# A change to a kernel

A Trainium2 kernel in raw Bass. Each change is traced through the code before it is run; then its result is given, and at the end why.

## The inputs

From the reference program:

~~~python
kernel_name = 'mk_early_fusion_d2_tok_img256_r4_790c99'
~~~

The reference program's inputs, by name, type and shape:

~~~text
x: float32 [64, 64, 64, 4]
txt: float32 [64, 32, 64]
L0_tok_W: float32 [128, 4]
L0_tok_b: float32 [128]
L0_attn_Win: float32 [64, 64]
L0_attn_bin_: float32 [64]
L0_attn_Wout: float32 [64, 64]
L0_attn_bout: float32 [64]
L0_attn_A: float32 [4, 64, 64]
L0_attn_Bm: float32 [4, 64, 64]
L0_attn_Cm: float32 [4, 64, 64]
L0_attn_Dm: float32 [4, 64, 64]
L0_ffn_gate_w: float32 [64, 16]
L0_ffn_gate_b: float32 [16]
L0_ffn_w1: float32 [16, 64, 128]
L0_ffn_b1: float32 [16, 128]
L0_ffn_w2: float32 [16, 128, 64]
L0_ffn_b2: float32 [16, 64]
L0_ffn_gamma: float32 [64]
L0_ffn_beta: float32 [64]
L1_attn_Wq: float32 [64, 512]
L1_attn_bq: float32 [512]
L1_attn_Wk: float32 [64, 512]
L1_attn_bk: float32 [512]
L1_attn_Wv: float32 [64, 512]
L1_attn_bv: float32 [512]
L1_attn_Wu: float32 [512, 64]
L1_attn_bu: float32 [64]
L1_ffn_U_i: float32 [64, 64]
L1_ffn_V_i: float32 [64, 64]
L1_ffn_b_i: float32 [64]
L1_ffn_U_f: float32 [64, 64]
L1_ffn_V_f: float32 [64, 64]
L1_ffn_b_f: float32 [64]
L1_ffn_U_c: float32 [64, 64]
L1_ffn_V_c: float32 [64, 64]
L1_ffn_b_c: float32 [64]
L1_ffn_U_o: float32 [64, 64]
L1_ffn_V_o: float32 [64, 64]
L1_ffn_b_o: float32 [64]
~~~

## The kernel

This version passes the check below. Parts that the changes do not touch are left out, as marked.

~~~python
from contextlib import ExitStack
import concourse.bass as bass
from concourse import mybir
F32 = mybir.dt.float32
F32R = mybir.dt.float32r
BF16 = mybir.dt.bfloat16
ALU = mybir.AluOpType
ACT = mybir.ActivationFunctionType
AX_X = mybir.AxisListType.X
def early_fusion(nc, x, txt, tok_W, tok_b, Win, bin_, Wout, bout, A, Bm, Cm, Dm,
                 gate_w, gate_b, w1, b1, w2, b2, gamma, beta,
                 Wq, bq, Wk, bk, Wv, bv, Wu, bu,
                 U_i, V_i, b_i, U_c, V_c, b_c, U_o, V_o, b_o, out):
    NB, TX, D, NF = x.shape
    TT = txt.shape[1]
    T = TX + TT
    NM = T // 2
    NK = NM // 2
# ... lines 19 to 21 left out
    E, _, F = w1.shape
    NH = Wq.shape[1] // D
    NP = NH // 2
    EPS = 1e-5
    NEG = -1e30
    CH = 8
    NC = NM // CH
    KC = 4
    NJ = NK // KC
    QM = 4
    NQ = NM // QM
    RB = 32
    NR = T // RB
    GA = 16
# ... lines 36 to 38 left out
    with ExitStack() as ctx:
        def sb(name, shape, dt=F32):
            return ctx.enter_context(nc.sbuf_tensor(name, shape, dt))
# ... lines 42 to 45 left out
        UT = sb("UT", [128, NK, 2, D])
        UF = sb("UF", [128, NK, 128])
        Y1 = sb("Y1", [128, NM * D])
        Y2 = sb("Y2", [128, NM * D])
        XC = sb("XC", [128, NM * D])
        BIG = sb("BIG", [128, 32 * D * NF])
# ... lines 52 to 54 left out
        ident = sb("ident", [128, 128])
# ... lines 56 to 75 left out
        st = sb("st", [128, 4, NM])
# ... lines 77 to 81 left out
        w2s = sb("w2s", [F, E, D])
        b2f = sb("b2f", [3 * E, 2, D])
        b2p = sb("b2p", [3 * E, 3, 2 * D], BF16)
        gs = sb("gs", [128, 8, NM])
        sel = sb("sel", [64 + 3 * E, E, F], BF16)
        rev = sb("rev", [128, E])
# ... lines 88 to 93 stand in the diff
        b3 = sb("b3", [128, 3, NP])
        MMs = sb("MMs", [128, 2, 2, D])
        Wus = sb("Wus", [128, NP, D])
        NPt = sb("NPt", [128, NP, D])
        bus = sb("bus", [128, 1])
        am = sb("am", [128, 3, 4, 2 * GA])
# ... lines 100 to 102 left out
        def S(name):
            if name not in sems:
                sems[name] = sem(name)
            return sems[name]
        PS = ctx.enter_context(nc.psum_tensor("PS", [128, 8, 512], F32))
# ... lines 108 to 110 left out
        GP = UF[:, :, :].rearrange("p k c -> p (k c)").bitcast(BF16)
        PSb = PS[:, :, :].bitcast(BF16)
        MO = BIG[:, 0:2 * 512]
# ... lines 114 to 116 left out
        CW = 1024
        Xcen, Xsqr, Xnrm = [t[:, 0:512].rearrange("p (m d) -> p m d", d=D) for t in (XC, Y2, Y1)]
        AO = XD
        XA = BIG[:, 2048:2048 + TOK]
        XAb = XA.rearrange("p (b t) -> p b t", t=T)
        XAc = XA.rearrange("p (b c k a s) -> p c k a s b", c=NC, k=4, a=2, s=2)
# ... lines 123 to 129 stand in the diff
        G3 = 3 * HN
        Tb = LS[:, 0:2 * G3].rearrange("p (a c) -> p a c", a=2)
        TC = LS[:, 2 * G3:2 * G3 + HN]
        Cb = LS[:, 7 * HN:9 * HN].rearrange("p (a c) -> p a c", a=2)
        HC = LS[:, 9 * HN:10 * HN]
        HB = LS[:, 10 * HN:14 * HN].rearrange("p (a c) -> p a c", a=4)
        Ysum = Y1[:, 0:512].rearrange("p (m d) -> p m d", d=D)
        Ygam = Y1[:, 512:1024].rearrange("p (m d) -> p m d", d=D)
        Ynrm = Y1[:, 1024:1536].rearrange("p (m d) -> p m d", d=D)
        Ycen = XC[:, 2048:3072].rearrange("p (r m d) -> p r m d", r=2, d=D)
        Ysqr = Y2[:, 2048:3072].rearrange("p (r m d) -> p r m d", r=2, d=D)
        Xr = BIG[:, :].rearrange("p (m c) -> p m c", c=D * NF)
# ... lines 142 to 145 left out
        def ssm_scale(pool, l, j):
            n = l * NJ + j
            sj = slice(j * KC * 2, (j + 1) * KC * 2)
            pool.wait_ge(S("s_v"), n + 1)
            pool.tensor_tensor(st[:, 3, sj], st[:, 2, sj], mhalf[:, 0:KC * 2], ALU.pow).then_inc(S("s_r"), 1)
            pool.wait_ge(S("s_r"), n + 1)
            pool.tensor_tensor(ssm_cols(UT, j).rearrange("p (a d) -> p a d", d=D),
                               XC[:, j * 512:j * 512 + 512].rearrange("p (a d) -> p a d", d=D),
                               st[:, 3, sj].unsqueeze(2).to_broadcast([128, KC * 2, D]), ALU.mult).then_inc(S("s_un"), 1)
        def ssm_cols(t, j):
            return t[:, j * KC:(j + 1) * KC, :, :].rearrange("p k h d -> p (k h d)")
        def ln_dve(dve, p, src, ready, order=range(NC), between=None):
            def front(i, c):
# ... lines 159 to 161 left out
                dve.tensor_reduce(st[:, 0, sc], src[:, sc, :], AX_X, ALU.add).then_inc(S("ln_s"), 1)
                dve.wait_ge(S("ln_s"), n)
                dve.scalar_tensor_tensor(XC[:, c * 512:c * 512 + 512].rearrange("p (a d) -> p a d", d=D),
                                         st[:, 0, sc].unsqueeze(2).to_broadcast([128, CH, D]), -1.0 / D, src[:, sc, :],
                                         ALU.mult, ALU.add).then_inc(S("ln_c"), 1)
            def back(i, c):
# ... lines 168 to 170 left out
                dve.tensor_reduce(st[:, 2, sc], Y2[:, c * 512:c * 512 + 512].rearrange("p (a d) -> p a d", d=D),
                                  AX_X, ALU.add).then_inc(S("ln_v0"), 1)
                dve.wait_ge(S("ln_v0"), n)
                dve.tensor_scalar(st[:, 2, sc], st[:, 2, sc], 1.0 / D, EPS, ALU.mult, ALU.add).then_inc(S("ln_v"), 1)
# ... lines 175 to 187 left out
        def ln_pool(pool, p, dst, order=range(NC)):
# ... lines 189 to 192 left out
                pool.tensor_tensor(st[:, 3, sc], st[:, 2, sc], mhalf[:, 0:CH], ALU.pow).then_inc(S("ln_r"), 1)
# ... lines 194 to 196 left out
        def ln_no(j, r):
            return 2 * NC + 2 * j + r + 1
        def ln_last(c):
            return 4 * NC + c + 1
        def ln_part(r):
            return slice(r * CH, (r + 1) * CH)
# ... lines 203 to 215 left out
        def xs_pe(pe, lnp, after):
            for c in range(NC):
                pe.wait_ge(S("ln_o"), lnp * NC + c + 1)
                if c >= 2:
                    pe.wait_ge(S("xs_l"), 2 * (c - 1))
# ... lines 221 to 227 left out
        def xs_act(act, after):
            for c in range(NC):
                act.wait_ge(S("xs_tp"), c + 1)
                for a in range(2):
                    act.activation(XDp()[0:64, 4 * c:4 * c + 4, a, :], bank4(4 + c % 2)[64 * a:64 * a + 64], ACT.Copy).then_inc(S("xs_h"), 1)
                after(c)
        def xs_dve(dve, after):
            for c in range(NC):
                for a in range(2):
                    dve.wait_ge(S("xs_h"), 2 * c + a + 1)
                    dve.tensor_copy(XDp()[64:128, 4 * c:4 * c + 4, a, :], bank4(4 + c % 2)[64 * a:64 * a + 64]).then_inc(S("xs_l"), 1)
# ... lines 239 to 245 left out
        UNITS = []
        for r in range(NR):
            for g in range(NB // GA):
                for v in range(1 << r):
                    n = GA >> r
                    UNITS.append((r, r * (NB // GA) + g, GA * g + n * v, n, RB * (r + 1), v == 0, v == (1 << r) - 1))
        JOBS = [0]
# ... lines 253 to 258 stand in the diff
            return 128 if un[0] < 2 else un[4]
        def scores(un):
# ... lines 261 to 267 stand in the diff
            return stat_a(u, k).unsqueeze(3).to_broadcast([128, 2, UNITS[u][3], UNITS[u][4]])
        def next_u(u, us):
            r, G, v = UNITS[u][0], UNITS[u][1], u - first_unit(UNITS[u][1])
            if G + 1 >= NG or first_unit(G + 1) not in us:
                return ()
            return ((0, 1), (v,), ((), (0,), (1,), ())[v] if r == 2 else ())[r]
        block = ctx.enter_context(nc.Block())
        @block.sync
        def _(sp):
# ... lines 277 to 287 left out
            for s in range(2):
                r = slice(64 * s, 64 * s + 64)
# ... lines 290 to 292 left out
            sp.dma_start(binr[:, :], bin_.rearrange("(a n) -> a n", a=1).to_broadcast([128, D])).then_inc(S("ld_bd"), 16)
            sp.dma_start(boutr[:, :], bout.rearrange("(a n) -> a n", a=1).to_broadcast([128, D])).then_inc(S("ld_bd"), 16)
# ... lines 295 to 312 left out
            for t, v, n in ((gbr, gate_b, E), (gam, gamma, D), (bet, beta, D)):
                sp.dma_start(t[:, :], v.rearrange("(a n) -> a n", a=1).to_broadcast([128, n])).then_inc(S("ld_moe"), 16)
            ov = out.rearrange("b (m s) d -> s b m d", s=2)
            with sp.Fori(0, T // 4) as i:
                sp.wait_ge(S("l_out"), 2 * i + 2)
                for h in range(2):
                    sp.dma_start(ov[h, :, bass.ds(2 * i, 2), :], X[64 * h:64 * h + 64, bass.ds(2 * i, 2), :]).then_inc(S("st"), 16)
            sp.wait_ge(S("st"), 16 * 2 * (T // 4))
        @block.gpsimd
        def _(pool):
            done = {}
            def seq(ins, name):
                done[name] = done.get(name, 0) + 1
                ins.then_inc(S(name), 1)
                pool.wait_ge(S(name), done[name])
            seq(pool.memset(bds[:, :, :], 0.0), "bds0")
            seq(pool.memset(ident[:, :], 0.0), "id0")
            seq(pool.affine_select(out=ident[:, :], in_=ident[:, :], compare_op=ALU.not_equal, fill=1.0,
                               base=0, pattern=[[-1, 128]], channel_multiplier=1), "ident")
            seq(pool.memset(o128[:, :], 1.0 / HD), "cst")
            seq(pool.memset(cD[:, :], 1.0 / D), "cst")
            seq(pool.memset(mhalf[:, :], -0.5), "cst")
            seq(pool.memset(WB[:, :, :], 0.0), "cst")
            seq(pool.memset(lnab[:, :, 0], 1.0 / D), "cst")
            seq(pool.memset(lnab[:, :, 1], EPS), "cst")
            seq(pool.memset(lnab[:, L - 1, 0:1], (1.0 + EPS) / D), "cst")
            seq(pool.memset(lnab[:, L - 1, 1:2], EPS * EPS), "cst")
            seq(pool.tensor_copy(identb[:, :], ident[:, :]), "identb")
            seq(pool.memset(sel[:, :, :], 0.0), "sel")
            for g in range(3):
                for r in range(2):
                    seq(pool.affine_select(out=sel[:, :, :], in_=sel[:, :, :], compare_op=ALU.not_equal, fill=1.0,
                                       base=-E * g - 64 * r, pattern=[[-1, E], [0, F]], channel_multiplier=1), "sel")
            seq(pool.memset(mask[:, :], 0.0), "mask")
            seq(pool.memset(valid[:, :], 1.0), "mask")
            for h in range(NP):
                r = slice(RB * h, RB * h + RB)
                seq(pool.affine_select(out=mask[r, :], in_=mask[r, :], compare_op=ALU.is_gt, fill=NEG, base=0,
# ... lines 351 to 356 stand in the diff
            ln_pool(pool, 0, lambda c: halves(X)[:, c % (NC // 2) * CH:(c % (NC // 2) + 1) * CH, c // (NC // 2), :], order=FOLD)
            pool.wait_ge(S("ld_at"), 16 * 8)
            pool.wait_ge(S("ld_ls"), 16 * 12)
            for t, f in ((b3[:, :, :], 1.0 / D), (U3[:, 0:3:2, :], 0.5), (V3[:, 0:3:2, :], 0.25), (V3[:, 1, :], 0.5)):
                seq(pool.tensor_scalar(t, t, f, None, ALU.mult), "wsc")
            pool.wait_ge(S("ld_moe"), 16 * 8)
            seq(pool.memset(b2p[:, :, D:2 * D], 0.0), "b2z")
            for i in range(3):
                seq(pool.tensor_copy(b2p[:, i, 0:D], b2f[:, i % 2, :]), "b2c")
                if i < 2:
                    seq(pool.tensor_tensor(b2f[:, (i + 1) % 2, :], b2f[:, i % 2, :], b2p[:, i, 0:D], ALU.subtract), "b2c")
            pool.wait_ge(S("ln_c"), NC)
            pool.wait_ge(S("ld_bd"), 16 * 8)
            pool.tensor_tensor(H[:, :, :], H[:, :, :], boutr[:, :].unsqueeze(1).to_broadcast([128, NM, D]), ALU.add).then_inc(S("hb"), 1)
            with pool.Fori(0, L) as l:
                for j in range(NJ):
                    ssm_scale(pool, l, j)
            ln_pool(pool, 1, lambda c: X[:, c * CH:(c + 1) * CH, :])
            pool.wait_ge(S("ln_c"), 2 * NC)
            pool.tensor_tensor(H[:, :, :], H[:, :, :], bet[:, :].unsqueeze(1).to_broadcast([128, NM, D]), ALU.add).then_inc(S("hb"), 1)
# ... lines 377 to 398 stand in the diff
            pool.wait_ge(S("ones"), 1)
            def norm(c):
                pool.wait_ge(S("ln_v"), ln_last(c))
                pool.tensor_tensor(st[:, 3, 0:CH], st[:, 2, 0:CH], mhalf[:, 0:CH], ALU.pow).then_inc(S("ln_r"), 1)
                pool.wait_ge(S("ln_r"), ln_last(c))
                pool.tensor_tensor(Xnrm, Xcen, st[:, 3, 0:CH].unsqueeze(2).to_broadcast([128, CH, D]), ALU.mult).then_inc(S("ln_o"), 1)
            norm(0)
            pool.wait_ge(S("ln_o"), ln_last(0))
            pool.wait_ge(S("ao_tp"), NQ)
# ... lines 408 to 412 left out
        def _(act):
# ... lines 414 to 417 left out
            def power(i):
                act.wait_ge(S("p_kry"), i + 1)
                nxt = (Am if i == 0 else (Am2 if i % 2 else Am))
                act.activation(nxt[:, 1, :, :], PS[0:D, 1, 0:L * D].rearrange("p (l m) -> p l m", l=L), ACT.Copy).then_inc(S("p_at"), 1)
            power(0)
# ... lines 423 to 429 left out
            for j in range(NJ):
                act.wait_ge(S("w_tp"), j + 1)
                act.activation(UF[:, j * KC:(j + 1) * KC, :], bank4(4 + j % 2), ACT.Copy).then_inc(S("w_x"), 1)
            for j in range(NJ):
                act.wait_ge(S("s_tp"), j + 1)
                act.activation(UF[:, j * KC:(j + 1) * KC, :], bank4(4 + j % 2), ACT.Copy).then_inc(S("s_uf"), 1)
# ... lines 436 to 458 left out
            for h in range(2):
# ... lines 460 to 462 left out
                act.activation(NPt[r, :, :], PS[r, 6 + h, 2 * D:(2 + NP) * D].rearrange("p (c d) -> p c d", d=D), ACT.Copy).then_inc(S("NPt"), 1)
# ... lines 464 to 468 left out
            def square(j, r):
                act.wait_ge(S("ln_c"), ln_no(j, r))
                act.activation(Ysqr[:, r, :, :], Ycen[:, r, :, :], ACT.Square).then_inc(S("ln_q"), 1)
            def turned(j, a):
                if a == 0:
                    act.wait_ge(S("xs_tp"), NC + j + 1)
                r = slice(64 * a, 64 * a + 64)
                act.activation(XAc[0:64, j, :, a, :, :], PS[r, 7, :].rearrange("p (k s b) -> p k s b", k=4, s=2),
                               ACT.Identity, bias=1.0).then_inc(S("xs_h"), 1)
            def experts(i, first=False):
                for qq in range(2):
                    for e in range(E):
# ... lines 481 to 485 left out
                        if e == 1 and not (first and qq == 0):
                            act.wait_ge(S("m_d"), i * 2 * E + qq * E + 4)
                            act.activation(MO[:, (1 - qq) * 512:(2 - qq) * 512], PS[:, 6, :], ACT.Copy).then_inc(S("m_mo"), 1)
# ... lines 489 to 492 left out
                        if not first and e % 2:
                            if P in (7, 12):
                                square(i - 1, (P - 7) // 5)
                            if P == 14:
                                turned(i - 1, 0)
                                turned(i - 1, 1)
            experts(0, first=True)
            for i in range(1, NC):
# ... lines 501 to 510 stand in the diff
                    act.wait_ge(S("a_s"), first_unit(G - 1))
                act.activation(Ub[G % 2][:, :, 2 * half, :], PS[:, 6, :].rearrange("p (b i) -> p b i", i=RB), ACT.Copy).then_inc(S("u_ev0"), 1)
            def z_out(u):
                r, G, b0, n, w = UNITS[u][0:5]
                o = b0 % GA
                for k in range(n // 4):
# ... lines 517 to 520 left out
                    if G >= 2:
                        act.wait_ge(S("a_o"), G - 1)
                    act.activation(Zs[G % 2][:, o + k:o + n:n // 4, :], PS[:, 4, :].rearrange("p (x c) -> p x c", x=4),
                                   ACT.Copy).then_inc(S("z_ev0"), 1)
            def attend(us):
                for half in range(2):
                    u_out(UNITS[us[0]][1], half)
                for x in range(us[0], us[-1] + DRAIN + 2):
                    if x in us:
                        act.wait_ge(S("a_sub"), x + 1)
                        act.activation(probs(x), probs(x), ACT.Exp).then_inc(S("a_e"), 1)
                    if x - 4 in us and UNITS[x - 4][6]:
                        r, G, b0 = UNITS[x - 4][0:3]
                        b0 = b0 // GA * GA
                        act.wait_ge(S("a_o"), G + 1)
                        act.activation(AO[:, :].rearrange("p (t b) -> p b t", b=NB)[:, b0:b0 + GA, RB * r:RB * r + RB],
                                       PS[:, 6, :].rearrange("p (b i) -> p b i", i=RB), ACT.Identity, bias=bus[:, 0:1]).then_inc(S("o_ev"), 1)
                    if x in us and 0 in next_u(x, us):
                        u_out(UNITS[x][1] + 1, 0)
                    if x - 2 in us:
                        u, W = x - 2, rows(UNITS[x - 2])
                        act.wait_ge(S("a_t"), u + 1)
                        if u >= 2:
                            act.wait_ge(S("a_z"), JOBS[u - 1])
                        act.activation(PT[0:W, u % 2, :, :, :], PS[0:W, 2:4, :].rearrange("p a (x c) -> p a x c", x=4), ACT.Copy).then_inc(S("pt_ev"), 1)
                    if x - 3 in us:
# ... lines 547 to 552 stand in the diff
                act.activation(Xsqr, Xcen, ACT.Square).then_inc(S("ln_q"), 1)
            def copy_x(c, k):
                act.wait_ge(S("x_tp"), 2 * c + k + 1)
                act.activation(XF[0:D, bass.ds(c * CW + k * 512, 512)], PS[0:D, k, :], ACT.Copy).then_inc(S("x_f"), 1)
            def gates(c, u):
                t = 2 * CH * c + u
# ... lines 559 to 584 left out
        def _(dve):
            dve.wait_ge(S("ident"), 1)
            for h in range(2):
                dve.tensor_copy(ii[64 * h:64 * h + 64, :], ident[64 * h:64 * h + 64, 64 * h:64 * h + 64]).then_inc(S("ii"), 1)
# ... lines 589 to 745 left out
            def settle(j, k):
                def step(*ks):
                    return k in ks
                if step(0, 1, 2, 3):
                    q, odd = k // 2, k % 2
                    ps = PS[:, 7, :].rearrange("p (m a d) -> p m a d", a=2, d=D)[:, :, odd, :]
                    y = Ysum[:, q * QM:(q + 1) * QM, :]
                    if odd:
                        dve.wait_ge(S("mo_y"), 4 * j + k)
                        dve.tensor_tensor(y, ps, y, ALU.add).then_inc(S("mo_y"), 1)
                    else:
                        dve.wait_ge(S("mo_tp"), 2 * j + q + 1)
                        dve.tensor_tensor(y, ps, X[:, bass.ds(j * CH + q * QM, QM), :], ALU.add).then_inc(S("mo_y"), 1)
                if step(8):
                    dve.wait_ge(S("f_g"), j + 1)
                    h = H[:, bass.ds(j * CH, CH), :]
                    dve.tensor_tensor(h, h, Ygam, ALU.add).then_inc(S("f_h"), 1)
                    dve.wait_ge(S("f_h"), j + 1)
                r = 0 if k < 8 else 1
                src = H[:, bass.ds(j * CH, CH), :] if r else Ysum
                if step(4, 9):
                    if not r:
                        dve.wait_ge(S("mo_y"), 4 * j + 4)
                    dve.tensor_reduce(st[:, 0, ln_part(r)], src, AX_X, ALU.add).then_inc(S("ln_s"), 1)
                if step(5, 10):
                    dve.wait_ge(S("ln_s"), ln_no(j, r))
                    dve.scalar_tensor_tensor(Ycen[:, r, :, :], st[:, 0, ln_part(r)].unsqueeze(2).to_broadcast([128, CH, D]), -1.0 / D,
                                             src, ALU.mult, ALU.add).then_inc(S("ln_c"), 1)
                if step(6, 11):
                    dve.wait_ge(S("ln_q"), ln_no(j, r))
                    dve.tensor_reduce(st[:, 2, ln_part(r)], Ysqr[:, r, :, :], AX_X, ALU.add).then_inc(S("ln_v0"), 1)
                if step(7, 12):
                    dve.wait_ge(S("ln_v0"), ln_no(j, r))
                    dve.tensor_scalar(st[:, 2, ln_part(r)], st[:, 2, ln_part(r)], 1.0 / D, EPS, ALU.mult, ALU.add).then_inc(S("ln_v"), 1)
                if step(13, 14):
                    a = k - 13
                    r = slice(64 * a, 64 * a + 64)
                    dve.wait_ge(S("xs_h"), 2 * (NC + j) + a + 1)
                    dve.tensor_scalar(XAc[64:128, j, :, a, :, :], PS[r, 7, :].rearrange("p (k s b) -> p k s b", k=4, s=2),
                                      1.0, None, ALU.add).then_inc(S("xs_l"), 1)
            SETTLE = {2: (0, 1), 4: (2, 3), 5: (4,), 6: (5,), 7: (6, 7), 9: (8,), 10: (9,), 11: (10,), 12: (11, 12), 15: (13, 14)}
            def experts(i, first=False):
                for qq in range(2):
                    for e in range(E):
# ... lines 790 to 793 left out
                        dve.tensor_tensor(Hb[:, e % 4, :], PS[:, 4 + e % 2, :], Rb[:, e % 4, :], ALU.mult).then_inc(S("m_h"), 1)
# ... lines 795 to 798 left out
                            gate(1, step - 1)
                        if not first and e % 2:
                            for k in SETTLE.get(step // 2, ()):
                                settle(i - 1, k)
            experts(0, first=True)
# ... lines 804 to 820 stand in the diff
                    dve.wait_ge(S("a_s"), first_unit(G - 1))
                dve.tensor_copy(Ub[G % 2][:, :, 2 * half + 1, :], PS[:, 7, :].rearrange("p (b i) -> p b i", i=RB)).then_inc(S("u_ev1"), 1)
            def z_out(u):
                r, G, b0, n, w = UNITS[u][0:5]
                o = b0 % GA
                for k in range(n // 4):
# ... lines 827 to 830 left out
                    if G >= 2:
                        dve.wait_ge(S("a_o"), G - 1)
                    dve.tensor_copy(Zs[G % 2][:, o + k:o + n:n // 4, :], PS[:, 5, :].rearrange("p (x c) -> p x c", x=4)).then_inc(S("z_ev1"), 1)
            def attend(us):
                for half in range(2):
                    u_out(UNITS[us[0]][1], half)
                for x in range(us[0], us[-1] + DRAIN + 2):
                    if x - 1 in us:
                        u = x - 1
                        dve.wait_ge(S("a_e"), u + 1)
                        dve.tensor_reduce(stat_a(u, 1), probs(u), AX_X, ALU.add).then_inc(S("a_sm"), 1)
                        dve.wait_ge(S("a_sm"), u + 1)
                        if UNITS[u][0] == 0:
                            dve.reciprocal(stat_a(u, 2), stat_a(u, 1)).then_inc(S("a_rc"), 1)
                            dve.wait_ge(S("a_rc"), u + 1)
# ... lines 846 to 851 stand in the diff
                        dve.wait_ge(S("a_mx"), x + 1)
# ... lines 853 to 859 stand in the diff
                        dve.wait_ge(S("a_xt"), u + 1)
                        if u >= 2:
                            dve.wait_ge(S("a_z"), JOBS[u - 1])
                        dve.tensor_copy(XT[0:W, u % 2, :, :], PS[0:W, 7, 0:4 * D].rearrange("p (x d) -> p x d", d=D)).then_inc(S("xt_ev"), 1)
                    if x - 3 in us:
# ... lines 865 to 871 stand in the diff
                    for q in (2 * c, 2 * c + 1):
                        ps = PS[:, 4 + q % 4, :].rearrange("p (m a d) -> p m a d", a=2, d=D)
                        hc = H[:, q * QM:(q + 1) * QM, :]
                        if a == 0:
                            dve.wait_ge(S("ao_tp"), q + 1)
                        else:
                            dve.wait_ge(S("a_h"), 4 * c + q % 2 + 1)
                        dve.tensor_tensor(hc, ps[:, :, a, :], hc, ALU.add).then_inc(S("a_h"), 1)
            def norm(c, k):
                h = H[:, bass.ds(c * CH, CH), :]
                if k == 0:
                    dve.tensor_reduce(st[:, 0, 0:CH], h, AX_X, ALU.add).then_inc(S("ln_s"), 1)
                if k == 1:
                    dve.wait_ge(S("ln_s"), ln_last(c))
                    dve.scalar_tensor_tensor(Xcen, st[:, 0, 0:CH].unsqueeze(2).to_broadcast([128, CH, D]), -1.0 / D, h,
                                             ALU.mult, ALU.add).then_inc(S("ln_c"), 1)
                if k == 2:
                    dve.wait_ge(S("ln_q"), ln_last(c))
                    dve.tensor_reduce(st[:, 2, 0:CH], Xsqr, AX_X, ALU.add).then_inc(S("ln_v0"), 1)
                if k == 3:
                    dve.wait_ge(S("ln_v0"), ln_last(c))
                    dve.tensor_scalar(st[:, 2, 0:CH], st[:, 2, 0:CH], 1.0 / D, EPS, ALU.mult, ALU.add).then_inc(S("ln_v"), 1)
            def cell(i, u, first=False):
# ... lines 895 to 899 left out
                dve.scalar_tensor_tensor(Cb[:, 0, :], tb[:, 0:HN], 1.0, tb[:, HN:2 * HN], ALU.add, ALU.mult).then_inc(S("l_a"), 1)
                dve.wait_ge(S("l_a"), t + 1)
                if first and u == 0:
                    dve.tensor_scalar(Cb[:, 1, :], Cb[:, 0, :], 0.5, None, ALU.mult).then_inc(S("l_c"), 1)
                else:
                    dve.wait_ge(S("l_hc"), t)
                    dve.scalar_tensor_tensor(Cb[:, 1, :], Cb[:, 0, :], 0.5, HC, ALU.mult, ALU.add).then_inc(S("l_c"), 1)
                dve.wait_ge(S("l_tc"), t + 1)
                dve.scalar_tensor_tensor(HB[:, u, :], tb[:, 2 * HN:G3], 1.0, TC, ALU.add, ALU.mult).then_inc(S("l_h"), 1)
                dve.wait_ge(S("l_h"), t + 1)
                dve.scalar_tensor_tensor(HC, HB[:, u, :], 0.5, Cb[:, 1, :], ALU.mult, ALU.mult).then_inc(S("l_hc"), 1)
                if u % 2 == 0 and not (first and u == 0):
                    output(2 * i + u // 2 - 1, (u // 2 - 1) % 2)
            def output(m, par):
                dve.wait_ge(S("l_tp"), m + 1)
                dve.scalar_tensor_tensor(X[:, bass.ds(m, 1), :].rearrange("p a d -> p (a d)"), PS[:, 4 + par, 0:D], 0.5,
                                         H[:, bass.ds(m, 1), :].rearrange("p a d -> p (a d)"), ALU.mult, ALU.add).then_inc(S("l_out"), 1)
# ... lines 917 to 937 left out
        def _(pe):
# ... lines 939 to 976 left out
            def normalised(j):
# ... lines 978 to 980 left out
                for k in range(KC):
                    mm = pe.transpose(PS[:, 4 + j % 2, k * 128:k * 128 + 128], xk[:, j * KC + k, :, :].rearrange("p h d -> p (h d)"), ident[:, :])
                mm.then_inc(S("w_tp"), 1)
            def win(j):
# ... lines 985 to 987 left out
                for k in range(KC):
                    mm = pe.matmul(PS[:, j % 3, k * 128:k * 128 + 128], UF[:, j * KC + k, :], bdt[:, 0, :], start=True, stop=True)
                mm.then_inc(S("w_mm"), 1)
            def toeplitz(l, j):
                pe.wait_ge(S("s_uf"), l * NJ + j + 1)
                for tt in range(2 * KC * j, 2 * KC * (j + 1)):
                    o = T // 2 - 1 - tt
                    r = slice(64 * (tt % 2), 64 * (tt % 2) + 64)
                    mm = pe.matmul(PS[r, 6, 0:T], UF[:, tt // 2, r],
# ... lines 997 to 999 left out
            def du(l, j):
                if j >= 3:
                    pe.wait_ge(S("s_gelu"), l * NJ + j - 2)
                for k in range(KC):
                    mm = pe.matmul(PS[:, j % 3, k * 128:k * 128 + 128], UF[:, j * KC + k, :],
                                   bdt[:, l + 1, :], start=(k == 0), stop=False)
            def spread(j):
                c = Cx[:, :].rearrange("p (h k s) -> p s k h", h=2, s=2)
                for s in range(2):
                    r = slice(64 * s, 64 * s + 64)
                    mm = pe.matmul(PS[r, j % 3, :].rearrange("p (k h d) -> p k h d", h=2, d=D), ii[:, :].bitcast(F32),
                                   c[:, s, j * KC:(j + 1) * KC, :].unsqueeze(3).to_broadcast([128, KC, 2, D]), start=False, stop=True)
                mm.then_inc(S("s_du"), 1)
            def feature_major(j):
                for k in range(KC):
                    mm = pe.transpose(PS[:, 4 + j % 2, k * 128:k * 128 + 128], UT[:, j * KC + k, :, :].rearrange("p h d -> p (h d)"), ident[:, :])
# ... lines 1016 to 1127 left out
            def sums_out(j, q):
                pe.wait_ge(S("m_mo"), 2 * j + q + 3)
                if q:
                    pe.wait_ge(S("mo_y"), 4 * j + 2)
                else:
                    pe.wait_ge(S("xs_l"), 2 * (NC + j))
                for k in range(QM):
                    last = pe.transpose(PS[:, 7, k * 128:(k + 1) * 128], MO[:, q * 512 + k * 128:q * 512 + (k + 1) * 128], ident[:, :])
                last.then_inc(S("mo_tp"), 1)
            def norm_out(j):
                pe.wait_ge(S("ln_o"), ln_no(j, 1))
                pe.wait_ge(S("mo_y"), 4 * j + 4)
                for k in range(4):
                    last = pe.transpose(PS[:, 7, k * 128:k * 128 + 128], Ynrm[:, 2 * k:2 * k + 2, :].rearrange("p m d -> p (m d)"), ident[:, :])
                last.then_inc(S("xs_tp"), 1)
            def down(n):
                q, p = n // E, n % E
                if p == 0:
                    pe.wait_ge(S("m_mo"), q + 2)
# ... lines 1147 to 1151 left out
            def up(n):
                q, p = n // E, n % E
                pe.wait_ge(S("m_r"), n + 2)
                for e in (p, p + 1):
                    r = slice(64 * (e % 2), 64 * (e % 2) + 64)
                    pe.matmul(PS[:, e % 4, :], W1f[r, e, :], XD[r, q * 512:(q + 1) * 512], start=True, stop=True).then_inc(S("m_z"), 1)
            def weigh(n):
                q, p = n // E, n % E
                pe.wait_ge(S("m_h"), n + 4)
                for e in (p, p + 1):
                    r = slice(64 * (e % 2), 64 * (e % 2) + 3 * E)
                    pe.matmul(PS[:, 4 + e % 2, :], sel[r, e, :], GP[r, q * 512:(q + 1) * 512], start=True, stop=True).then_inc(S("m_g"), 1)
            for n in range(0, NQ * E, 2):
# ... lines 1165 to 1174 left out
                    if P == 12:
                        pe.wait_ge(S("gchain"), gates_done(1, GOPS))
                    gates_turn(P - 10)
                if i and P in (2, 4):
                    sums_out(i - 1, P // 4)
                if i and P == 14:
# ... lines 1181 to 1195 stand in the diff
                              start=True, stop=True).then_inc(S("a_u"), 1)
            def score(u):
                r, G, b0, n, w = UNITS[u][0:5]
                pe.wait_ge(S("u_ev0"), 2 * G + 2)
# ... lines 1200 to 1205 stand in the diff
                        pe.matmul(PS[:, a, b * w:(b + 1) * w], Ub[G % 2][p, b0 % GA + b, :, :].rearrange("p h i -> p (h i)"),
                                  XAb[p, b0 + b, 0:w], start=(b == 0), stop=False)
                for a in range(2):
# ... lines 1209 to 1214 stand in the diff
                if u:
# ... lines 1216 to 1222 stand in the diff
                pe.wait_ge(S("u_ev1"), nU)
                pe.wait_ge(S("xt_ev"), u)
                m = n // 4
                for x in range(4):
                    for k in range(m):
                        mm = pe.matmul(PS[w * k:w * k + w, 7, x * D:(x + 1) * D], XAb[0:64, b0 + m * x + k, 0:w], ident[0:64, 0:64],
                                       start=True, stop=True)
                mm.then_inc(S("a_xt"), 1)
            def gather(u):
                r, _, b0, n, w = UNITS[u][0:5]
                pe.wait_ge(S("pt_ev"), u + 1)
                pe.wait_ge(S("xt_ev"), u + 1)
                m = n // 4
                for k0 in range(0, m, 2):
# ... lines 1237 to 1240 left out
                    for x in range(4):
                        for k in ks:
                            p = slice(w * k, w * k + w)
                            for a in range(2):
                                mm = pe.matmul(PS[64 * a:64 * a + 64, 4 + (JOBS[u] + k) % 2, x * 128:(x + 1) * 128], XT[p, u % 2, x, :],
                                               PT[p, u % 2, a, x, :], start=True, stop=True)
                            if x == 3:
                                mm.then_inc(S("a_z"), 1)
            def project(G, u, nU):
                pe.wait_ge(S("u_ev0"), nU)
                pe.wait_ge(S("z_ev0"), (JOBS[u + 1] + 1) // 2)
                pe.wait_ge(S("z_ev1"), JOBS[u + 1] // 2)
                pe.wait_ge(S("o_ev"), G)
                for c in range(NP):
                    mm = pe.matmul(PS[64 * (c % 2):64 * (c % 2) + 64, 6, :], NPt[:, c, :], Zs[G % 2][:, :, RB * c:RB * c + RB],
                                   start=(c < 2), stop=(c >= 2))
                mm.then_inc(S("a_o"), 1)
            def attend(us):
                nU, nO, nX = 2 * UNITS[us[0]][1], UNITS[us[0]][1], us[0]
                for half in range(2):
                    queries(UNITS[us[0]][1], half, nU, nO, nX)
                    nU += 1
                for x in range(us[0], us[-1] + DRAIN + 2):
                    if x in us:
                        score(x)
                    if x - 4 in us and UNITS[x - 4][6]:
                        project(UNITS[x - 4][1], x - 4, nU)
                        nO += 1
# ... lines 1269 to 1274 stand in the diff
                        nX += 1
                    if x - 3 in us:
                        gather(x - 3)
# ... lines 1278 to 1287 stand in the diff
            for q in range(NQ):
                pe.wait_ge(S("o_ev"), NG)
                if q >= 4:
                    pe.wait_ge(S("a_h"), 4 * (q // 2 - 2) + 3 + q % 2)
                for k in range(QM):
                    m = q * QM + k
                    mm = pe.transpose(PS[:, 4 + q % 4, k * 128:(k + 1) * 128], AO[:, m * 128:(m + 1) * 128], ident[:, :])
                mm.then_inc(S("ao_tp"), 1)
            def turn_x(c, k):
                if k == 0:
                    pe.wait_ge(S("ln_o"), ln_last(c))
                    pe.nop().then_inc(S("x_go"), 1)
                for p in (2 * k, 2 * k + 1):
                    mm = pe.transpose(PS[0:D, p // 4, (p % 4) * 128:(p % 4 + 1) * 128], Xnrm[:, p, :], ident[:, :])
                if k % 2:
                    mm.then_inc(S("x_tp"), 1)
            def gates_x(k, g):
# ... lines 1305 to 1309 left out
                if g < 2:
                    dst = PS[:, 2 + k % 2, 0:8 * HN].rearrange("p (s g b) -> p s g b", g=2, b=HN)[:, :, g, :]
                else:
                    dst = PS[:, 6 + k % 2, 0:4 * HN].rearrange("p (s b) -> p s b", b=HN)
                for h in range(2):
                    mm = pe.matmul(dst[64 * h:64 * h + 64], U3[:, g, :], xt[:, :, h, :], start=(g != 1), stop=(k == 0), skip_group_check=True)
                return mm
            def gates_h(t):
                s, par = t % 4, t // 4 % 2
                pe.wait_ge(S("l_h"), t)
                for g in range(3):
                    b, o = (2 + par, (2 * s + g) * HN) if g < 2 else (6 + par, s * HN)
                    for h in range(2):
                        r = slice(64 * h, 64 * h + 64)
                        mm = pe.matmul(PS[r, b, o:o + HN], V3[r, g, :], HB[r, (t - 1) % 4, :], start=False, stop=True, skip_group_check=True)
                    if g:
                        mm.then_inc(S(("l_vg", "l_vo")[g - 1]), 1)
            def out_tp(m):
# ... lines 1328 to 1330 left out
                for a in range(2):
                    for h in range(2):
                        r = slice(64 * h, 64 * h + 64)
                        o = slice(64 * a + HN * h, 64 * a + HN * h + HN)
                        mm = pe.matmul(PS[o, 4 + m % 2, 0:D], HB[r, 2 * (m % 2) + a, :], ident[r, r], start=True, stop=True)
                mm.then_inc(S("l_tp"), 1)
# ... lines 1337 to 1377 left out
~~~

## The check

Each version is built for the chip and then run in the instruction-level simulator with its race detector on. The run must end, and the outputs must be finite and agree with the reference within bounds. A version can fail by a data race, a semaphore race, a deadlock, NaN or inf, wrong values, a read of memory that it has not written, or a refusal by the build. The simulator fills memory that was never written with NaN and refuses most reads of bytes that still belong to an earlier tile.

## Change 1, to the kernel above

~~~diff
--- before.py
+++ after.py
@@ -88,6 +88,7 @@
         gam = sb("gam", [128, D])
         bet = sb("bet", [128, D])
         mask = sb("mask", [128, RB], BF16)
+        maskT = sb("maskT", [128, NP, RB])
         valid = sb("valid", [128, 1])
         W3T = sb("W3T", [128, 3, NP, D])
         s3 = sb("s3", [128, 3 * NP])
@@ -123,7 +124,8 @@
         UTf = UT[:, :, :, :].rearrange("p k h d -> p (k h d)")
         Ub = [t.rearrange("p (b h i) -> p b h i", h=NP, i=RB) for t in (UTf[:, 0:2048], EX[:, 0:2048])]
         Zs = [t.rearrange("p (b c) -> p b c", b=GA) for t in (XC[:, 0:2048], EX[:, 2048:4096])]
-        Pb = Y1[:, :].rearrange("p (n a c) -> p n a c", n=3, a=2)
+        UFf = UF[:, :, :].rearrange("p k c -> p (k c)")
+        Pb = [t.rearrange("p (a c) -> p a c", a=2) for t in (Y1[:, 1536:2560], UFf[:, 0:1024], BIG[:, 1024:2048])]
         PT = Y2[:, 0:2048].rearrange("p (n a x c) -> p n a x c", n=2, a=2, x=4)
         XT = UTf[:, 2048:2560].rearrange("p (n x d) -> p n x d", n=2, x=4)
         HN = NB // 2
@@ -253,6 +255,7 @@
         for un in UNITS:
             JOBS.append(JOBS[-1] + un[3] // 4)
         DRAIN = 4
+        TAIL = {0: (0, 1), 1: (2, 3, 4, 5), 2: (6, 7), 3: (8, 9, 10), 4: (11, 12), 5: (13, 14)}
         def first_unit(G):
             return [un[1] for un in UNITS].index(G)
         def rows(un):
@@ -261,7 +264,7 @@
             return PS[:, 0:2, 0:un[3] * un[4]].rearrange("p a (b w) -> p a b w", w=un[4])
         def probs(u):
             un = UNITS[u]
-            return Pb[:, u % 3, :, 0:un[3] * un[4]].rearrange("p a (b w) -> p a b w", w=un[4])
+            return Pb[u % 3][:, :, 0:un[3] * un[4]].rearrange("p a (b w) -> p a b w", w=un[4])
         def stat_a(u, k):
             return am[:, u % 3, k, 0:2 * UNITS[u][3]].rearrange("p (a b) -> p a b", a=2)
         def spread_a(u, k):
@@ -351,6 +354,11 @@
                                    pattern=[[-1, RB]], channel_multiplier=1), "mask")
                 seq(pool.affine_select(out=valid[r, :], in_=valid[r, :], compare_op=ALU.is_gt, fill=0.0, base=0,
                                    pattern=[[0, 1]], channel_multiplier=1), "mask")
+            seq(pool.memset(maskT[:, :, :], 0.0), "mask")
+            for h in range(128 // RB):
+                r = slice(RB * h, RB * h + RB)
+                seq(pool.affine_select(out=maskT[r, :, :], in_=maskT[r, :, :], compare_op=ALU.is_gt, fill=NEG, base=0,
+                                   pattern=[[0, NP], [1, RB]], channel_multiplier=-1), "mask")
             seq(pool.memset(bus[D:128, :], 0.0), "bus0")
             for e in range(E):
                 seq(pool.memset(rev[:, e:e + 1], float(E - e)), "rev")
@@ -377,22 +385,24 @@
             def power(j, r):
                 pool.wait_ge(S("ln_v"), ln_no(j, r))
                 pool.tensor_tensor(st[:, 3, ln_part(r)], st[:, 2, ln_part(r)], mhalf[:, 0:CH], ALU.pow).then_inc(S("ln_r"), 1)
+            def settle(j, r):
+                dst = (Ygam, Ynrm)[r]
+                power(j, r)
+                pool.wait_ge(S("ln_r"), ln_no(j, r))
+                pool.tensor_tensor(dst, Ycen[:, r, :, :], st[:, 3, ln_part(r)].unsqueeze(2).to_broadcast([128, CH, D]),
+                                   ALU.mult).then_inc(S("ln_o"), 1)
+                if r == 0:
+                    pool.wait_ge(S("ln_o"), ln_no(j, r))
+                    pool.tensor_tensor(dst, dst, gam[:, :].unsqueeze(1).to_broadcast([128, CH, D]), ALU.mult).then_inc(S("f_g"), 1)
             with pool.Fori(0, NC - 1) as j:
-                for r, dst in ((0, Ygam), (1, Ynrm)):
-                    power(j, r)
-                    pool.wait_ge(S("ln_r"), ln_no(j, r))
-                    pool.tensor_tensor(dst, Ycen[:, r, :, :], st[:, 3, ln_part(r)].unsqueeze(2).to_broadcast([128, CH, D]),
-                                       ALU.mult).then_inc(S("ln_o"), 1)
-                    if r == 0:
-                        pool.wait_ge(S("ln_o"), ln_no(j, r))
-                        pool.tensor_tensor(dst, dst, gam[:, :].unsqueeze(1).to_broadcast([128, CH, D]), ALU.mult).then_inc(S("f_g"), 1)
-            for r in range(2):
-                power(NC - 1, r)
-            pool.wait_ge(S("ln_o"), 4 * NC)
+                settle(j, 0)
+                settle(j, 1)
             def attend(us):
                 for u in us:
                     pool.wait_ge(S("a_rv"), u + 1)
                     pool.tensor_tensor(probs(u), probs(u), spread_a(u, 3), ALU.mult).then_inc(S("a_pn"), 1)
+                    if u in (1, 3):
+                        settle(NC - 1, u // 2)
             attend(range(len(UNITS)))
             pool.wait_ge(S("ao_tp"), 2)
             pool.memset(XF[D:D + 1, 0:CW], 1.0).then_inc(S("ones"), 1)
@@ -501,10 +511,6 @@
                 experts(i)
             act.wait_ge(S("m_d"), NQ * E + 4)
             act.activation(MO[:, 512:1024], PS[:, 6, :], ACT.Copy).then_inc(S("m_mo"), 1)
-            for r in range(2):
-                square(NC - 1, r)
-            for a in range(2):
-                turned(NC - 1, a)
             def u_out(G, half):
                 act.wait_ge(S("a_u"), 4 * G + 2 * half + 1)
                 if G >= 2:
@@ -547,6 +553,11 @@
                         z_out(x - 3)
                     if x in us and 1 in next_u(x, us):
                         u_out(UNITS[x][1] + 1, 1)
+                    if x in (1, 3):
+                        square(NC - 1, x // 2)
+                    if x == 5:
+                        turned(NC - 1, 0)
+                        turned(NC - 1, 1)
             attend(range(len(UNITS)))
             def square_x(c):
                 act.wait_ge(S("ln_c"), ln_last(c))
@@ -804,17 +815,6 @@
             dve.wait_ge(S("hb"), 2)
             for i in range(1, NC):
                 experts(i)
-            for k in range(15):
-                settle(NC - 1, k)
-                if k in (7, 12):
-                    r = 0 if k == 7 else 1
-                    dst = (Ygam, Ynrm)[r]
-                    dve.wait_ge(S("ln_r"), ln_no(NC - 1, r))
-                    dve.tensor_tensor(dst, Ycen[:, r, :, :], st[:, 3, ln_part(r)].unsqueeze(2).to_broadcast([128, CH, D]),
-                                      ALU.mult).then_inc(S("ln_o"), 1)
-                    if r == 0:
-                        dve.wait_ge(S("ln_o"), ln_no(NC - 1, r))
-                        dve.tensor_tensor(dst, dst, gam[:, :].unsqueeze(1).to_broadcast([128, CH, D]), ALU.mult).then_inc(S("f_g"), 1)
             def u_out(G, half):
                 dve.wait_ge(S("a_u"), 4 * G + 2 * half + 2)
                 if G >= 2:
@@ -846,6 +846,14 @@
                             dve.tensor_scalar(stat_a(u, 3), stat_a(u, 2), valid[:, 0:1], None, ALU.mult).then_inc(S("a_rv"), 1)
                         else:
                             dve.reciprocal(stat_a(u, 3), stat_a(u, 1)).then_inc(S("a_rv"), 1)
+                    if x in us and UNITS[x][0] == 0:
+                        dve.wait_ge(S("a_st"), x + 1)
+                        if x >= 3:
+                            dve.wait_ge(S("a_t"), x - 2)
+                        dve.tensor_tensor(Pb[x % 3].rearrange("p a (q c) -> p (a q) c", q=4), PS[:, 0:2, :].rearrange("p a (q c) -> p (a q) c", q=4),
+                                          maskT[:, :, :].rearrange("p h i -> p (h i)").unsqueeze(1).to_broadcast([128, 8, 128]), ALU.add).then_inc(S("st_ev"), 1)
+                        if 0 in next_u(x, us):
+                            u_out(UNITS[x][1] + 1, 0)
                     if x in us:
                         dve.wait_ge(S("a_s"), x + 1)
                         dve.tensor_reduce(stat_a(x, 0), scores(UNITS[x]), AX_X, ALU.max).then_inc(S("a_mx"), 1)
@@ -853,7 +861,7 @@
                         if x >= 3:
                             dve.wait_ge(S("a_t"), x - 2)
                         dve.tensor_tensor(probs(x), scores(UNITS[x]), spread_a(x, 0), ALU.subtract).then_inc(S("a_sub"), 1)
-                        if 0 in next_u(x, us):
+                        if UNITS[x][0] and 0 in next_u(x, us):
                             u_out(UNITS[x][1] + 1, 0)
                     if x - 2 in us:
                         u, W = x - 2, rows(UNITS[x - 2])
@@ -865,7 +873,9 @@
                         z_out(x - 3)
                     if x in us and 1 in next_u(x, us):
                         u_out(UNITS[x][1] + 1, 1)
-            dve.wait_ge(S("mask"), 2 + 2 * NP)
+                    for k in TAIL.get(x, ()):
+                        settle(NC - 1, k)
+            dve.wait_ge(S("mask"), 3 + 2 * NP + 128 // RB)
             attend(range(len(UNITS)))
             def att_residual(c):
                 for a in range(2):
@@ -1181,15 +1191,17 @@
                     norm_out(i - 1)
             pe.wait_ge(S("m_h"), NQ * E + 4)
             down(NQ * E - 2)
-            for q in range(2):
-                sums_out(NC - 1, q)
-            norm_out(NC - 1)
+            pe.wait_ge(S("m_mo"), NQ + 2)
+            pe.wait_ge(S("xs_h"), 4 * NC - 2)
+            pe.wait_ge(S("xs_l"), 4 * NC - 2)
             def queries(G, half, nU, nO, nX):
                 r, b0 = G // (NB // GA), G % (NB // GA) * GA
                 pe.wait_ge(S("u_ev0"), nU)
                 pe.wait_ge(S("u_ev1"), nU)
                 pe.wait_ge(S("o_ev"), nO)
                 pe.wait_ge(S("xt_ev"), nX)
+                pe.wait_ge(S("xs_h"), 2 * NC + 4 * r + 4)
+                pe.wait_ge(S("xs_l"), 2 * NC + 4 * r + 4)
                 for h in range(2):
                     p = slice(64 * h, 64 * h + 64)
                     pe.matmul(PS[:, 6 + h, :], MMs[p, half, :, :].rearrange("p a d -> p (a d)"), XAb[p, b0:b0 + GA, RB * r:RB * r + RB],
@@ -1200,6 +1212,15 @@
                 pe.wait_ge(S("u_ev1"), 2 * G + 2)
                 if u:
                     pe.wait_ge(S("a_sub"), u)
+                if r == 0:
+                    for x in range(4):
+                        for k in range(4):
+                            for a in range(2):
+                                p = slice(64 * a, 64 * a + 64)
+                                mm = pe.matmul(PS[RB * k:RB * k + RB, a, x * 128:(x + 1) * 128], XAb[p, b0 + 4 * x + k, 0:RB],
+                                               Ub[G % 2][p, 4 * x + k, :, :].rearrange("p h i -> p (h i)"), start=True, stop=True)
+                    mm.then_inc(S("a_st"), 1)
+                    return
                 for b in range(n):
                     for a in range(2):
                         p = slice(64 * a, 64 * a + 64)
@@ -1209,6 +1230,12 @@
                     mm = pe.matmul(scores(UNITS[u])[:, a, :, RB * r:RB * r + RB], identb[:, :],
                                    mask[:, :].unsqueeze(1).to_broadcast([128, n, RB]), start=False, stop=True)
                 mm.then_inc(S("a_s"), 1)
+            def turn_s(u):
+                pe.wait_ge(S("st_ev"), u + 1)
+                for a in range(2):
+                    for x in range(4):
+                        mm = pe.transpose(PS[:, a, x * 128:(x + 1) * 128], Pb[u % 3][:, a, x * 128:(x + 1) * 128], ident[:, :])
+                mm.then_inc(S("a_s"), 1)
             def turn_p(u):
                 W = rows(UNITS[u])
                 pe.wait_ge(S("a_pn"), u + 1)
@@ -1216,7 +1243,7 @@
                     pe.wait_ge(S("pt_ev"), u)
                 for a in range(2):
                     for x in range(4):
-                        mm = pe.transpose(PS[0:W, 2 + a, x * 128:(x + 1) * 128], Pb[:, u % 3, a, x * W:(x + 1) * W], ident[:, :])
+                        mm = pe.transpose(PS[0:W, 2 + a, x * 128:(x + 1) * 128], Pb[u % 3][:, a, x * W:(x + 1) * W], ident[:, :])
                 mm.then_inc(S("a_t"), 1)
             def turn_keys(u, nU):
                 r, _, b0, n, w = UNITS[u][0:5]
@@ -1269,6 +1296,8 @@
                     if x in us and 0 in next_u(x, us):
                         queries(UNITS[x][1] + 1, 0, nU, nO, nX)
                         nU += 1
+                    if x in us and UNITS[x][0] == 0:
+                        turn_s(x)
                     if x - 2 in us:
                         turn_p(x - 2)
                         turn_keys(x - 2, nU)
@@ -1278,10 +1307,17 @@
                     if x in us and 1 in next_u(x, us):
                         queries(UNITS[x][1] + 1, 1, nU, nO, nX)
                         nU += 1
-            pe.wait_ge(S("xs_h"), 4 * NC)
-            pe.wait_ge(S("xs_l"), 4 * NC)
+                    if x in (0, 1, 5):
+                        pe.wait_ge(S("u_ev1"), nU)
+                        pe.wait_ge(S("xt_ev"), nX)
+                        if x < 2:
+                            sums_out(NC - 1, x)
+                            pe.wait_ge(S("mo_y"), 4 * NC - 2 + 2 * x)
+                        else:
+                            norm_out(NC - 1)
+                            pe.wait_ge(S("xs_l"), 4 * NC)
             pe.wait_ge(S("wsc"), 4)
-            pe.wait_ge(S("mask"), 2 + 2 * NP)
+            pe.wait_ge(S("mask"), 3 + 2 * NP + 128 // RB)
             pe.wait_ge(S("MMs"), 2)
             pe.wait_ge(S("NPt"), 2)
             attend(range(len(UNITS)))
~~~

### Trace

1. The diff, in order.
   - New `maskT` [128, NP, RB].
   - `Pb` becomes three separate views: `Y1[1536:2560]`, `UFf[0:1024]`, `BIG[1024:2048]`.
   - New `TAIL` table; `probs` indexes the list.
   - Pool fills `maskT` (semaphore `mask`), and its settle becomes a function, called for chunk NC-1 after units 1 and 3.
   - ACT moves `square` to x=1 and x=3, and `turned` to x=5.
   - DVE loses its serial settle, adds the masked copy for r=0 (`a_st`, `st_ev`), moves one `u_out`, and runs `TAIL`.
   - PE drops the serial tail, adds waits on `m_mo`, `xs_h` and `xs_l`, scores r=0 transposed into banks 0 and 1, adds `turn_s`, and places `sums_out`/`norm_out` (bank 7) at x = 0, 1, 5.

2. Sizes. The old `Pb` split all of `Y1` as 3 x 2 x c. A 512-column bank gives NM*D = 3072, so with D=64: NM=48, T=96, NC=6, NR=3, NQ=12. `Ub` with 2048 = 16*NP*32 gives NP=4, and 64-partition halves give NB=64. Units 0..3 are r=0 (n=16, w=32), 4..11 are r=1 and 12..27 are r=2.

3. Does a new `Pb` overlap live settle data? Settle uses `Y1[0:1536]`, `XC[2048:3072]`, `Y2[2048:3072]` and `MO` in `BIG[0:1024]`. Attention uses `Y1[1536:2560]`, `XC[0:2048]`, `Y2[0:2048]`, `BIG[1024:2048]`, and `XA` from 2048. All are disjoint. `UF[0:1024]` holds part of `GP`, last read by `weigh`. PE passes `m_h` at `NQ * E + 4` before any score, and DVE writes `Pb[1]` only after `a_st` 2, so `GP` is dead. Lines 114 to 116 may name other views; they are left out.

4. Is the transposed score the same matrix? For b=4x+k the matmul puts key t at partition 32k+t and column 128x+32h+i. `turn_s` transposes each 128 block to partition 32h+i, column 128x+32k+t = 32b+t. That is what `scores` with w=32 reads. Output start partitions are 0, 32, 64 and 96. Halves a=0 and a=1 are different row tiles but go to banks 0 and 1, so the row-tile collision in the Trainium skill's PSUM page does not arise. Each product is complete in one `start=True` matmul, and a later start clears bits, not data.

5. Mask: `pattern=[[0, NP], [1, RB]], channel_multiplier=-1` keeps i-t > 0. The old mask kept partition i minus column t > 0, the same condition. In row i=0 all keys become -1e30; max and subtraction give 0, exp gives 1, the sum is 32, and `valid` zeroes the result. No inf arises. The count is 1+1+2*4+1+4 = 15, and `3 + 2 * NP + 128 // RB` = 15, so both consumers wait for the last fill.

6. Operands of the DVE add: one PSUM input, `maskT` in SBUF, fp32 output in SBUF. The merge of a (stride 512) with q (4 x 128) is regular. Only one tensor comes from PSUM, as the PSUM page demands.

7. Reuse of `Pb` and banks 0/1. The add for x=3 waits `a_t` >= 1, so unit 0 was transposed out. `turn_s` waits `st_ev` before overwriting banks 0/1. The subtract writes the same `Pb` after `a_s` >= x+1, which follows those transposes. The next score waits `a_sub` >= u. `a_s` still rises once per unit, in unit order.

8. Entry to attention without the old tail. Bank 6 was last copied by ACT at `m_mo` 14 = NQ+2, which is waited on. Bank 7's last readers, chunk 4, give `xs_h` and `xs_l` 22 = 4*6-2, also waited on. Queries for r need chunks 0..2r+1: thresholds 16, 20, 24. Value 24 is reached at x=5; r=2 queries begin at x=10.

9. Trip x=0. PE: score(0), `a_st`=1, queries(1,0), `turn_s` waits `st_ev` 1. DVE gives `st_ev`, then `u_out(1,0)`, then waits `a_s`. Can that cross-block? queries(1,0) needs only `u_ev` 2, already reached, and precedes `turn_s`; DVE's `a_u` >= 6 is met by it. ACT exps unit 0, then `u_out(1,0)`, releasing queries(1,1). PE waits `u_ev1` 4 and runs `sums_out(5,0)`. DVE steps 0, 1 raise `mo_y` to 22, which PE awaits.

10. x=1: `sums_out(5,1)` needs `mo_y` 22; steps 2 and 3 give 24, then steps 4 and 5 give `ln_c` 23. ACT's square at x=1 awaits 23. x=2: DVE step 6 awaits `ln_q` 23, and step 7 gives `ln_v` 23. Pool has issued `a_pn` 2 before `settle(5,0)`, so turn_p(0) and turn_p(1) do not depend on it. x=3: step 8 awaits `f_g` 6 from pool, then `ln_c` 24; ACT squares. x=4: `ln_v` 24 at the end of DVE's trip. Does DVE need anything from pool behind `settle(5,1)` before that? It needs `a_xt` 3, behind turn_p(2), hence `a_pn` 3, which pool issued before unit 3. No cycle.

11. x=5: `norm_out` awaits `ln_o` 24, which pool gives after `ln_v` 24 of x=4; before it PE awaits `u_ev1` and `xt_ev` 4, both earlier in DVE's trip than steps 13, 14. ACT `turned` awaits `xs_tp` 12, DVE awaits `xs_h` 23 and 24, PE awaits `xs_l` 24. During these XA writes PE is parked, so even its interleaved reads cannot race. ACT's a=1 read and DVE's a=0 read of bank 7 use different quadrants.

12. Moved `u_out` at x=3 writes `Ub[0]` for G=4 after `a_s` >= 3, so unit 2 has finished reading it. r=1 and r=2 units keep the old place. On ACT, `u_out(2,·)` waits `a_s` >= 1 likewise.

13. Removed pool wait on `ln_o` 4*NC: `ln_o` now has pool alone as incrementer here; `settle(5,1)` is awaited by PE, and the later `norm(0)` follows through `ln_v` 25 after all attention. `st` rows of chunk 5 are therefore finished. `ln_no(5,1)` = 24 matches the old numbering.

14. `maskT` adds 512 bytes per partition; a total cannot be formed from the printed lines.

15. Forecast: no fault found. The riskiest new access is the shared use of bank 7 between attention and the deferred settle, closed by PE's waits on `u_ev1`, `xt_ev`, `mo_y` and `xs_l` around each insertion. What remains is the unseen aliases and the space total.

Verdict before the run: it passes the check (chance of passing: 87 in 100).

### Result

The version passed the check. It also gave the right result on a Trainium2 chip.

## Why change 1 passed

A near version failed with a data race:

~~~text
PsumBankConflict: PSUM bank conflict (core 0): PE WRITE(PS) and the earlier DVE READ(PS) both use PSUM bank 7, partitions 0-31, and nothing orders them: the earlier instruction is DVE instruction #551 and engine PE is only synchronized with DVE instructions through #550.
Prior Instruction I-3236 : DVE TensorScalarPtr wait:S[xs_h]>=21 out=[dt.float32@BIG_set+526400:[[8192, 64], [4, 4], [1, 2], [96, 64]]] in=[dt.float32@PS_set+3584:[[4096, 64], [1, 512]], 1] op0=AluOpType.add reverse0=False op1=AluOpType.bypass reverse1=False apply_transpose=False is_tensor_scalar_addr=False is_scalar_tensor_tensor=False is_tensor_tensor_scan=False negate_second_output=False  update:S[xs_l]++1
[cut]
~~~

From that version to this one:

~~~diff
--- before.py
+++ after.py
@@ -1192,4 +1192,7 @@
             pe.wait_ge(S("m_h"), NQ * E + 4)
             down(NQ * E - 2)
+            pe.wait_ge(S("m_mo"), NQ + 2)
+            pe.wait_ge(S("xs_h"), 4 * NC - 2)
+            pe.wait_ge(S("xs_l"), 4 * NC - 2)
             def queries(G, half, nU, nO, nX):
                 r, b0 = G // (NB // GA), G % (NB // GA) * GA
~~~

The easiest place to break was bank 7 at the entry to attention. The old tail held PE back: `sums_out(NC - 1, 0)` waited `xs_l` 22 before writing that bank. With it moved into attention, `queries` becomes the first writer, and its own `pe.wait_ge(S("xs_l"), 2 * NC + 4 * r + 4)` asks only 16 for r=0.

The near version lacks the three waits before `queries`. Its message shows the gap: the DVE read waiting `xs_h` >= 21 is `settle` step 13 for chunk 4 (2*(6+4)+0+1), reading partitions 0-63 at offset 3584 = 7*512, bank 7. PE knew DVE only through #550, and the read is #551. The PE write is likely the h=1 matmul of the first `queries`, into `PS[:, 6 + h, :]`; the message names only PE and PS.

`pe.wait_ge(S("xs_l"), 4 * NC - 2)` asks 22, the second chunk-4 read, so both DVE reads are finished. `xs_h` 22 covers ACT's reads, and `m_mo` 14 covers ACT's last copy out of bank 6. That engines sharing a bank and quadrant need an order is the rule of the message and of the Trainium skill's PSUM page. Later, `u_ev1`, `xt_ev`, `mo_y` and `xs_l` waits bracket the bank-7 insertions.

The trace in hindsight. The forecast was right. Step 8 decided it: it tied bank 7's last readers to chunk 4 and to the value 22, which is the order the near version lost. Steps 9 to 11 then closed the insertions at x = 0, 1 and 5, and their counts (`mo_y` 22 and 24, `ln_no` 23 and 24, `xs_h` 23 and 24) recount correctly. The pass settles two open doubts for this build and run: the space total of step 14, whose added 512 bytes fit, and the unprinted aliases of step 3, which showed no conflict. Both of those steps rested on left-out lines. The separate chip run gave the right result too.

To carry over. When a serial tail is moved into a later phase, list the waits that left with it and check that the new first writer of each PSUM bank is ordered after the last reader, directly (here by a wait for its final count) or through another engine's increment, and not only after a lower count meant for its own data.
